# Graph layer: normalised neighbour and edge sums, two-layer MLP, residual add

A Trainium2 kernel in raw Bass, and a series of changes to it. Each change is traced through the code, then its result is given.

The main path works in `DTS` rounds of up to two 128-node tiles. In round `j` the tensor engine counts source nodes with `count(j, u)` and the scalar engine moves the counts out of PSUM with `copy_counts`, with `count` waiting on `copied` so that it stays at most two steps ahead. One round later the tensor engine multiplies those counts with the three parts of `h` and adds the edge rows through one-hot windows, all into `sum_ps[m % 2]`; edge rows arrive through four slots ordered by `edges_in` and `edges_done`. Another round later `copy_agg`, `hidden`, `relu`, `rows` and `add_rows` apply the two weight matrices and add `x_sb`, each handing over to the next by a semaphore. If `flag_i` is set, a slower second path recomputes the sums and the output.

## The inputs

The reference program's inputs, by name, type and shape:

~~~text
x: float32 [6250, 64]
src: int32 [206250]
dst: int32 [206250]
edge_attr_64: float32 [206250, 64]
L0_gnn_W1: float32 [64, 128]
L0_gnn_b1: float32 [128]
L0_gnn_W2: float32 [128, 64]
L0_gnn_b2: float32 [64]
~~~

## The kernel

This version passes the check below. Parts that the changes do not touch are left out, as marked.

~~~python
import numpy as np
import concourse.bass as bass
from concourse import mybir
from contextlib import ExitStack
def build_gnn_layer(nc, x, src, dst, edge, w1, b1, w2, b2, out):
    f32, i32, bf16 = mybir.dt.float32, mybir.dt.int32, mybir.dt.bfloat16
    ALU = mybir.AluOpType
    ACT = mybir.ActivationFunctionType
    AX = mybir.AxisListType
    P = 128
    N, F = x.shape
    E = dst.shape[0]
    HID = w1.shape[1]
    EPS = 1e-5
    NT = -(-N // P)
    NLAST = N - (NT - 1) * P
    SLOTS = 64
    LAST = NT // 2
    DTS = LAST + 1
    HALF = 56
    assert NT % 2 == 1 and 2 * HALF >= NLAST and HALF % 8 == 0
    ROWP, STEP = 125, 66
    PER = E // ROWP
    PR = PER // STEP
    ROWS = ROWP * PR
    assert ROWS * STEP == E
    CK, KK, W = 18, 2, 24
    CHUNK = P * KK
    RANGE = CK * CHUNK
    SLOT_EDGES = 4
    TILES_E = CK * KK
    BATCH = 32
    HI = 50
    FAR_NODE = -1.0
    def steps_of(j):
        return 16 if j < LAST else HALF // 8
    def step_index(j, u):
        return 16 * j + u
    def batches_of(j):
        return 4 if j < LAST else 2
    def batch_pairs(j, b):
        return BATCH if j < LAST or b == 0 else HALF - BATCH
    def batch_end(n):
        if n < 4 * LAST:
            return 4 * n + 3
        return 16 * LAST + (3 if n == 4 * LAST else HALF // 8 - 1)
    def tiles_in(j):
        return 2 if j < LAST else 1
    def share(number, first, last, turn):
        if not first <= turn <= last:
            return range(0)
        n, t = last - first + 1, turn - first
        return range(number * t // n, number * (t + 1) // n)
    h_dram = nc.dram_tensor("h_rows", (P * NT, F), f32, kind="Internal").ap()
    comb_dram = nc.dram_tensor("comb_rows", (E + SLOTS, 2), i32, kind="Internal").ap()
    ctx = ExitStack()
    with ctx:
        def sb(name, shape, dt=f32):
            return ctx.enter_context(nc.sbuf_tensor(name, shape, dt))
        def ps(name, shape, dt=f32):
            return ctx.enter_context(nc.psum_tensor(name, shape, dt))
        def sem(name):
            return ctx.enter_context(nc.semaphore(name))
# ... lines 64 to 159 left out
        SLICES = 2
        CUTS = [NT * s // SLICES for s in range(SLICES + 1)]
# ... lines 162 to 179 left out
        edges_in = [sem(f"edges_in{b}") for b in range(SLOT_EDGES)]
        edges_done, sums_done = sem("edges_done"), sem("sums_done")
        agg_copied, hid_made, relu_made = sem("agg_copied"), sem("hid_made"), sem("relu_made")
        rows_made, rows_added = sem("rows_made"), sem("rows_added")
        rows_out = [sem("rows_out0"), sem("rows_out1")]
        far_found, worst_made, worst_turned, flag_made = (
            sem("far_found"), sem("worst_made"), sem("worst_turned"), sem("flag_made"))
        def bc(ap, shape):
            return ap.to_broadcast(shape)
        with nc.Block() as block:
            def x_slice_dmas(s):
                return (CUTS[s] < NT - 1) + (CUTS[s + 1] == NT)
            @block.sync
            def _(sp):
                sp.dma_start(dst_sb[:, 0:PER], dst.rearrange("(p e) -> p e", e=PER)).then_inc(dst_in, 16)
                with nc.allow_non_contiguous_dma(reason="the first dst of each following row"):
                    sp.dma_start(dst_sb[0:ROWP - 1, PER:PER + 1],
                                 dst[PER:E].rearrange("(p e) -> p e", e=PER)[:, 0:1]).then_inc(dst_in, 16)
# ... lines 198 to 200 left out
                for s in range(SLICES):
                    lo, hi = CUTS[s], CUTS[s + 1]
                    full = min(hi, NT - 1)
                    sp.dma_start(x_sb[:, lo:full, :],
                                 x[lo * P:full * P, :].rearrange("(t p) f -> p t f", p=P)).then_inc(x_in[s], 16)
                    if hi == NT:
                        sp.wait_ge(x_zero, 1)
                        sp.dma_start(x_sb[0:NLAST, NT - 1, :], x[(NT - 1) * P:N, :]).then_inc(x_in[s], 16)
                sp.wait_ge(const_made, 1)
                sp.dma_start(comb_dram[E:E + SLOTS, :], pad_sb[:, :].bitcast(i32)).then_inc(comb_out, 16)
                sp.wait_ge(comb_made, 3)
                sp.dma_start(comb_dram[0:E, :].rearrange("(p e) w -> p (e w)", p=ROWP),
                             comb_sb.bitcast(i32)).then_inc(comb_out, 16)
                sp.dma_start(w1_sb[0:F, :], w1[:, :]).then_inc(w_in, 16)
                sp.dma_start(w1_sb[F:2 * F, :], w1[:, :]).then_inc(w_in, 16)
                sp.dma_start(w2_sb[:, :], w2[:, :]).then_inc(w_in, 16)
                sp.dma_start(b1_col[:, :], b1[:].rearrange("(p o) -> p o", o=1)).then_inc(w_in, 16)
                sp.dma_start(b2_all[:, :], b2[:].rearrange("(o f) -> o f", o=1).to_broadcast([P, F])).then_inc(w_in, 16)
                def load_edges(t, first):
                    if t >= SLOT_EDGES:
                        sp.wait_ge(edges_done, t - SLOT_EDGES + 1)
                    for c in range(0, CK, CK // 2):
                        sp.dma_start(edges[t % SLOT_EDGES][:, c:c + CK // 2, :],
                                     edge[bass.ds(first + c * CHUNK, RANGE // 2), :].rearrange(
                                         "(c p k) f -> p c (k f)", p=P, k=KK)).then_inc(edges_in[t % SLOT_EDGES], 16)
                def load_dst_rows(j, h, first):
                    sp.dma_start(dst_rows[j % 2][h * CK:(h + 1) * CK, :],
                                 dst[bass.ds(first, RANGE)].rearrange("(c e) -> c e", e=CHUNK)
                                 ).then_inc(dst_rows_in[j % 2], 16)
                def store_rows(f):
                    sp.wait_ge(rows_added, f + 1)
                    if f < LAST:
                        sp.dma_start(out[2 * f * P:(2 * f + 2) * P, :].rearrange("(h p) f -> p h f", p=P),
                                     o_sb[f % 2][:, :, :]).then_inc(rows_out[f % 2], 16)
                    else:
                        sp.dma_start(out[2 * f * P:N, :], o_sb[f % 2][0:NLAST, 0, :]).then_inc(rows_out[f % 2], 16)
                sp.wait_ge(comb_made, 3)
                for j in range(DTS):
                    if j < LAST:
                        sp.wait_ge(r0_made, j + 1)
                        _, firsts = nc.values_load_multi_w_load_instructions(
                            r0_i[0:1, 2 * j:2 * j + 2], engines=[mybir.EngineType.SP], min_val=0, max_val=E - RANGE,
                            skip_runtime_bounds_check_because="held to the last range of edges")
                    else:
                        firsts = [E - RANGE]
                    if j >= 2:
                        sp.wait_ge(rel_made, j - 1)
                    for h in range(tiles_in(j)):
                        load_dst_rows(j, h, firsts[h])
                    for h in range(tiles_in(j)):
                        load_edges(2 * j + h, firsts[h])
                    if j == 1:
                        sp.wait_ge(h_made, SLICES)
                        sp.dma_start(h_dram.rearrange("(t p) f -> p t f", p=P), h_sb[:, :, :]).then_inc(h_out, 16)
                    if j >= 2:
                        store_rows(j - 2)
                store_rows(DTS - 2)
                store_rows(DTS - 1)
                sp.wait_ge(h_out, 16)
                sp.wait_ge(rows_out[0], 16 * (LAST // 2 + 1))
                sp.wait_ge(rows_out[1], 16 * ((LAST + 1) // 2))
            @block.scalar
            def _(act):
# ... lines 264 to 278 left out
                act.wait_ge(h_made, SLICES)
                nc.scalar.copy(h_parts[:, :, 0, :], h_sb[:, :, :]).then_inc(part_made, 1)
                def take_part(part):
                    act.wait_ge(rest_made, part)
                    nc.scalar.copy(h_parts[:, :, part, :], sq_sb).then_inc(part_made, 1)
                def take_codes(j):
                    act.wait_ge(turned, j + 1)
                    if j >= 2:
                        act.wait_ge(hots_made, 4 * (j - 1))
                    nc.scalar.copy(codes[j % 2][:, :, :, :],
                                   bc(codes_ps.rearrange("p (c i o) -> p c i o", c=2, o=1), [P, 2, P, 2])
                                   ).then_inc(codes_made, 1)
                def take_rel(j):
                    act.wait_ge(rel_turned, j + 1)
                    if j >= 2:
                        act.wait_ge(e_hots, 2 * (j - 1))
                    used = tiles_in(j) * CK
                    nc.scalar.copy(rel_sb[j % 2][:, :, :, :].rearrange("p h c k -> p k (h c)")[:, :, 0:used],
                                   rel_ps.rearrange("p (k r) -> p k r", k=KK)[:, :, 0:used]).then_inc(rel_copied, 1)
                def copy_agg(f):
                    act.wait_ge(sums_done, f + 1)
                    act.wait_ge(edges_done, min(2 * f + 2, NT))
                    if f >= 1:
                        act.wait_ge(hid_made, f)
                    cols = 2 * P if f < LAST else 2 * HALF
                    nc.scalar.copy(agg_sb[:, 0:cols], sum_ps[f % 2][:, 0:cols]).then_inc(agg_copied, 1)
                def relu(f):
                    act.wait_ge(hid_made, f + 1)
                    act.wait_ge(w_in, 80)
                    if f >= 1:
                        act.wait_ge(rows_made, f)
                    cols = 2 * P if f < LAST else 2 * HALF
                    nc.scalar.activation(hid_sb[:, 0:cols], hid_ps[:, 0:cols], ACT.Relu,
                                         bias=b1_col[:, 0:1]).then_inc(relu_made, 1)
                def copy_counts(j, u):
                    g = step_index(j, u)
                    act.wait_ge(counted, g + 1)
                    half = P if j < LAST else HALF
                    nc.scalar.copy(
                        counts[j % 2][:, :, 0:2 * half].rearrange("p s (h i) -> p h s i", h=2)[:, :, :, 8 * u:8 * u + 8],
                        count_ps[g % 2][:, :, 0:8 * NT].rearrange("p h (i s) -> p h s i", s=NT)).then_inc(copied, 1)
                take_codes(0)
                for j in range(DTS + 1):
                    f = j - 2
                    if f >= 0:
                        copy_agg(f)
                    for u in range(steps_of(j) if j < DTS else 0):
                        copy_counts(j, u)
                        if u == 1 and f >= 0:
                            relu(f)
                        if j == 0 and u == 3:
                            take_part(1)
                        if j == 0 and u == 10:
                            take_part(2)
                        if u == min(7, steps_of(j) - 1):
                            take_rel(j)
                        if u == 9 and j + 1 < DTS:
                            take_codes(j + 1)
                relu(DTS - 2)
                copy_agg(DTS - 1)
                relu(DTS - 1)
            @block.gpsimd
            def _(pool):
                steps = [0]
                def chain(instruction):
                    steps[0] += 1
                    instruction.then_inc(pool_step, 1)
                    pool.wait_ge(pool_step, steps[0])
                def table(ap, pattern, base, by_partition=0):
                    return nc.gpsimd.iota(ap, pattern, base=base, channel_multiplier=by_partition,
                                          allow_small_or_imprecise_dtypes=True)
                nc.gpsimd.memset(pad_sb[:, 0:1], 0.0)
                chain(nc.gpsimd.memset(pad_sb[:, 1:2], FAR_NODE))
                nc.gpsimd.memset(rp_f[:, :], float(E))
                nc.gpsimd.memset(r0_f[:, :], float(E - RANGE))
                nc.gpsimd.memset(ones_b[:, :], 1.0)
                table(iota_lo[:, :], [[1, P]], 0)
# ... lines 356 to 361 left out
                chain(table(node_f[:, :], [[P, NT + 1]], 0, 1))
                nc.gpsimd.tensor_scalar(node_f[:, NT:NT + 1], node_f[:, NT:NT + 1], float(HALF - P), None, ALU.add)
                chain(nc.gpsimd.affine_select(out=wide[:, :], in_=ones[:, :], compare_op=ALU.is_equal, fill=0.0,
                                              base=P - 1, pattern=[[-1, 2 * P]], channel_multiplier=1))
                chain(nc.gpsimd.tensor_copy(ident_b[:, :], ident))
                pool.sem_inc(const_made, 1)
                def edge_tables():
                    last_shift = float(NLAST - (31 * 4 + 16))
                    nc.gpsimd.tensor_scalar(tile_base[:, :], iota_p[0:2 * CK, :], float(CK), None, ALU.is_ge)
                    nc.gpsimd.tensor_scalar(low_row[:, 0, :], low_raw[:, 0:CK], 0.0, float(P - W), ALU.max, ALU.min)
                    chain(nc.gpsimd.tensor_scalar(low_row[:, 1, :], low_raw[:, 0:CK], last_shift, 0.0, ALU.add, ALU.max))
                    nc.gpsimd.tensor_scalar(tile_base[:, :], tile_base[:, :], float(P), None, ALU.mult)
                    chain(nc.gpsimd.tensor_scalar(low_row[:, 1, :], low_row[:, 1, :], float(P - W), None, ALU.min))
                    for v in range(2):
                        last = nc.gpsimd.tensor_tensor(
# ... lines 377 to 381 left out
                def gather_rows(j):
                    if j >= 2:
                        pool.wait_ge(below_made, j - 1)
                    for h in range(tiles_in(j)):
                        t = 2 * j + h
                        nc.gpsimd.indirect_dma_start(
                            out=g2[j % 2][:, h, :], out_offset=None, in_=dst.rearrange("(r e) -> r e", e=STEP),
                            in_offset=bass.IndirectOffsetOnAxis(ap=row_i[:, t:t + 1], axis=0)).then_inc(rows_in[j % 2], 16)
                def find_below(j):
                    n = tiles_in(j)
                    pool.wait_ge(rows_in[j % 2], 32 * (j // 2) + 16 * n)
                    if j >= 2:
                        pool.wait_ge(cnt_made, j - 1)
                    for h in range(n):
                        last = nc.gpsimd.tensor_scalar(below[j % 2][:, h, :], g2[j % 2][:, h, :],
                                                       node_f[:, 2 * j + h:2 * j + h + 1], None, ALU.is_lt)
                    last.then_inc(below_made, 1)
                def place_ranges(j):
                    n = tiles_in(j)
# ... lines 401 to 403 left out
                    if j < LAST:
                        nc.gpsimd.tensor_scalar(r0_f[0:1, 2 * j:2 * j + n], rp_f[0:1, 2 * j:2 * j + n],
                                                float(E - RANGE), None, ALU.min).then_inc(r0_set, 1)
                    nc.gpsimd.tensor_copy(ell_idx[j % 2][:, 0:n], rp_f[:, 2 * j:2 * j + n]).then_inc(idx_made, 1)
                    if j < LAST:
                        pool.wait_ge(r0_set, j + 1)
                        nc.gpsimd.tensor_copy(r0_i[0:1, 2 * j:2 * j + n], r0_f[0:1, 2 * j:2 * j + n]).then_inc(r0_made, 1)
                    else:
                        pool.wait_ge(shift_made, 1)
                        nc.gpsimd.tensor_copy(ell_idx[j % 2][0:HALF, 1:2], shift_f[0:HALF, :]).then_inc(idx_made, 1)
                def gather_slots(j):
                    pool.wait_ge(idx_made, j + 1 + (j == LAST))
# ... lines 416 to 424 left out
                def make_rel(j):
                    n = tiles_in(j)
                    pool.wait_ge(dst_rows_in[j % 2], 32 * (j // 2) + 16 * n)
                    if j >= 2:
                        pool.wait_ge(rel_turned, j - 1)
                    nc.gpsimd.tensor_scalar(rel_rows[j % 2][0:n * CK, :], dst_rows[j % 2][0:n * CK, :],
                                            float(2 * j * P), tile_base[0:n * CK, 0:1],
                                            ALU.subtract, ALU.subtract).then_inc(rel_made, 1)
                def rest_of_h(part):
                    whole = h_sb[:, :, :] if part == 0 else sq_sb
                    pool.wait_ge(part_made, part + 1)
                    if part:
                        pool.wait_ge(rest_made, part)
                    nc.gpsimd.tensor_tensor(sq_sb, whole, h_parts[:, :, part, :], ALU.subtract).then_inc(rest_made, 1)
                pool.wait_ge(rows_made_idx, 1)
                gather_rows(0)
# ... lines 441 to 461 left out
            def _(dve):
                steps = [0]
                def chain(instruction):
                    steps[0] += 1
                    instruction.then_inc(dve_step, 1)
                    dve.wait_ge(dve_step, steps[0])
                def per_node(ap, s):
                    count = CUTS[s + 1] - CUTS[s]
                    return bc(ap[:, CUTS[s]:CUTS[s + 1]].rearrange("p (t o) -> p t o", o=1), [P, count, F])
                def subtract_mean(s):
                    at = slice(CUTS[s], CUTS[s + 1])
                    dve.wait_ge(x_in[s], 16 * x_slice_dmas(s))
                    chain(nc.vector.tensor_reduce(mean[:, at], x_sb[:, at, :], AX.X, ALU.add))
                    chain(nc.vector.tensor_scalar(mean[:, at], mean[:, at], 1.0 / F, None, ALU.mult))
                    nc.vector.tensor_tensor(h_sb[:, at, :], x_sb[:, at, :], per_node(mean, s),
                                            ALU.subtract).then_inc(mean_sub, 1)
                def variance(s):
                    at = slice(CUTS[s], CUTS[s + 1])
                    dve.wait_ge(squared, s + 1)
                    nc.vector.tensor_reduce(var[:, at], sq_sb[:, at, :], AX.X, ALU.add).then_inc(var_made, 1)
                def normalize():
                    dve.wait_ge(std_made, 1)
                    chain(nc.vector.reciprocal(rstd[:, :], std[:, :]))
                    for s in range(SLICES):
                        part = h_sb[:, CUTS[s]:CUTS[s + 1], :]
                        nc.vector.scalar_tensor_tensor(out=part, in0=part, scalar=0.0, in1=per_node(rstd, s),
                                                       op0=ALU.max, op1=ALU.mult).then_inc(h_made, 1)
# ... lines 489 to 496 left out
                    def against(out_ap, table_ap, values, width, op):
                        return nc.vector.tensor_tensor(
                            out_ap.rearrange("p (k w) -> p k w", w=width),
                            bc(table_ap.rearrange("p (o w) -> p o w", o=1), [ROWP, PR, width]),
                            bc(values[:, :, :], [ROWP, PR, width]), op)
# ... lines 502 to 504 left out
                def split_src():
                    dve.wait_ge(src_in, 16)
                    nc.vector.tensor_scalar(hi_i, src_sb, 7, 1, ALU.logical_shift_right,
                                            ALU.logical_shift_left).then_inc(split_made, 1)
                    nc.vector.tensor_scalar(lo_i, src_sb, P - 1, None, ALU.bitwise_and).then_inc(split_made, 1)
                def take_rows():
                    dve.wait_ge(rows_found, 1)
                    chain(nc.vector.tensor_scalar(row_base[:, :], row_ps, -1.0, 0.0, ALU.add, ALU.max))
                    nc.vector.tensor_copy(row_i[:, :], row_base[:, :]).then_inc(rows_made_idx, 1)
                    dve.wait_ge(rows_made_idx, 1)
                    chain(nc.vector.tensor_scalar(row_base[:, :], row_base[:, :], float(STEP), None, ALU.mult))
                def count_below(j):
                    n = tiles_in(j)
                    dve.wait_ge(below_made, j + 1)
                    nc.vector.tensor_reduce(cnt[j % 2][:, 0:n], below[j % 2][:, 0:n, :], AX.X, ALU.add).then_inc(cnt_made, 1)
                def set_pointers(j):
                    n = tiles_in(j)
                    dve.wait_ge(cnt_made, j + 1)
                    nc.vector.tensor_tensor(rp_f[:, 2 * j:2 * j + n], cnt[j % 2][:, 0:n], row_base[:, 2 * j:2 * j + n],
                                            ALU.add).then_inc(rp_made, 1)
                def match(j):
# ... lines 526 to 530 left out
                    for h in range(2):
                        at = slice(h * SLOTS, (h + 1) * SLOTS)
                        col = 2 * j + h
                        last = nc.vector.scalar_tensor_tensor(out=hi_m[j % 2][:, at], in0=nodes[:, at],
                                                              scalar=node_f[:, col:col + 1], in1=his[:, at],
                                                              op0=ALU.not_equal, op1=ALU.add)
                    last.then_inc(matched, 1)
                def hots(j, b):
                    n = 4 * j + b
# ... lines 540 to 544 left out
                    def one(out_ap, table_ap, which, width):
                        return nc.vector.tensor_tensor(
                            out_ap.rearrange("p i (a t) -> p i a t", t=2),
                            bc(table_ap.rearrange("p (o a t) -> p o a t", o=1, t=2), [P, pairs, width // 2, 2]),
                            bc(codes[j % 2][:, which, first:first + pairs, :].rearrange("p i (o t) -> p i o t", o=1),
                               [P, pairs, width // 2, 2]), ALU.is_equal)
                    one(lo_hot[n % 2][:, 0:pairs, :], iota_lo[:, :], 0, P)
                    one(hi_hot[n % 2][:, 0:pairs, :], iota_hi[:, :], 1, HI).then_inc(hots_made, 1)
                def edge_hots(m, h):
                    dve.wait_ge(rel_copied, m + 1)
                    t = 2 * m + h
                    if m >= 1:
                        dve.wait_ge(edges_done, t - 1)
                    nc.vector.tensor_tensor(
                        e_hot[h][:, :, :].rearrange("p (c k) w -> p c k w", k=KK),
                        bc(win_tab[:, m // LAST, :, :].rearrange("p c (o w) -> p c o w", o=1), [P, CK, KK, W]),
                        bc(rel_sb[m % 2][:, h, :, :].rearrange("p c (k o) -> p c k o", o=1), [P, CK, KK, W]),
                        ALU.is_equal).then_inc(e_hots, 1)
                def add_rows(f):
                    n = tiles_in(f)
                    dve.wait_ge(rows_made, f + 1)
                    if f == 0:
                        dve.wait_ge(bias_added, 1)
                    if f >= 2:
                        dve.wait_ge(rows_out[f % 2], 16 * (f // 2))
                    nc.vector.tensor_tensor(o_sb[f % 2][:, 0:n, :],
                                            out_ps[:, 0:n * F].rearrange("p (h f) -> p h f", f=F),
                                            x_sb[:, 2 * f:2 * f + n, :], ALU.add).then_inc(rows_added, 1)
                def limits():
                    nc.vector.memset(far_t[:, 0:1], float(SLOTS))
# ... lines 575 to 597 left out
                def make_flag():
                    dve.wait_ge(worst_turned, 1)
                    chain(nc.vector.tensor_reduce(flag_f[:, :], worst_ps[0:1, :], AX.X, ALU.max))
                    chain(nc.vector.tensor_scalar(flag_f[:, :], flag_f[:, :], 0.0, 1.0, ALU.max, ALU.min))
                    nc.vector.tensor_copy(flag_i[:, :], flag_f[:, :]).then_inc(flag_made, 1)
# ... lines 603 to 617 left out
                dve.wait_ge(const_made, 3)
                for j in range(DTS):
                    for b in range(batches_of(j)):
                        hots(j, b)
                        if b == 0 and j >= 1:
                            edge_hots(j - 1, 0)
                        if b == 1 and j >= 1:
                            edge_hots(j - 1, 1)
                        if b == 1 and j + 1 < DTS:
                            match(j + 1)
                        if b == 1 and j >= 2:
                            add_rows(j - 2)
                        if b == 3 and j == LAST - 2:
                            dve.wait_ge(shifted, 1)
                            nc.vector.tensor_copy(shift_f[0:P - HALF, :], shift_ps[0:P - HALF, :]).then_inc(shift_made, 1)
                        if b == (2 if j + 2 < LAST else 0) and j + 2 < DTS:
                            count_below(j + 2)
                        if b == (3 if j + 2 < LAST else 1) and j + 2 < DTS:
                            set_pointers(j + 2)
                edge_hots(DTS - 1, 0)
                limits()
                how_far()
                add_rows(DTS - 2)
                make_flag()
                add_rows(DTS - 1)
            @block.tensor
            def _(pe):
                pe.wait_ge(first_made, 1)
                for k in range(PR):
                    nc.tensor.matmul(row_ps, l_hot[:, k * P:(k + 1) * P], a_eq[:, k * NT:(k + 1) * NT],
                                     start=(k == 0), stop=False, skip_group_check=True)
                for k in range(PR):
                    last = nc.tensor.matmul(row_ps, ones_b[0:ROWP, :], a_lt[:, k * NT:(k + 1) * NT],
                                            start=False, stop=(k == PR - 1), skip_group_check=True)
                last.then_inc(rows_found, 1)
                pe.wait_ge(const_made, 2)
                def turn_codes(j):
                    pe.wait_ge(matched, j + 1)
                    if j >= 1:
                        pe.wait_ge(codes_made, j)
                        pe.wait_ge(rel_copied, j)
                    los = ell[j % 2][:, :, :, :].rearrange("p h s w -> p (h s w)").bitcast(bf16)[:, 0::4]
                    nc.tensor.transpose(codes_ps[:, 0:P], los, ident_b[:, :])
                    nc.tensor.transpose(codes_ps[:, P:2 * P], hi_m[j % 2][:, :], ident_b[:, :]).then_inc(turned, 1)
                def turn_rel(j):
                    n = tiles_in(j) * CK
                    pe.wait_ge(rel_made, j + 1)
                    if j >= 1:
                        pe.wait_ge(rel_copied, j)
                    if j == LAST - 1:
                        pe.wait_ge(shift_made, 1)
                    for k in range(KK):
                        last = nc.tensor.transpose(rel_ps[:, k * 2 * CK:k * 2 * CK + n],
                                                   rel_rows[j % 2][0:n, k:CHUNK:KK], ident[0:n, 0:n])
                    last.then_inc(rel_turned, 1)
                def count(j, u):
                    g = step_index(j, u)
                    n = 4 * j + u // 4
                    if u % 4 == 0:
                        pe.wait_ge(hots_made, n + 1)
                    if g >= 2:
                        pe.wait_ge(copied, g - 1)
                    for i in range(8):
                        at = u % 4 * 8 + i
                        for h in range(2):
                            rows = slice(h * SLOTS, (h + 1) * SLOTS)
                            last = nc.tensor.matmul(count_ps[g % 2][:, h, i * NT:(i + 1) * NT],
                                                    lo_hot[n % 2][rows, at, :], hi_hot[n % 2][rows, at, 0:NT],
                                                    start=True, stop=True)
                    last.then_inc(counted, 1)
                def sum_cols(m):
                    return 2 * P if m < LAST else 2 * HALF
                parts = h_parts[:, :, :, :].rearrange("p s a f -> p s (a f)")
                def high_sums(m, his):
                    cols = sum_cols(m)
                    for s in his:
                        nc.tensor.matmul(sum_ps[m % 2][:, 0:cols], parts[:, s, 0:2 * F],
                                         counts[m % 2][:, s, 0:cols], start=(s == 0), stop=False,
                                         skip_group_check=True)
                def low_sums(m, his):
                    cols = sum_cols(m)
                    for s in his:
                        half = slice(s % 2 * F, s % 2 * F + F)
                        last = nc.tensor.matmul(sum_ps[m % 2][half, 0:cols], parts[:, s, 2 * F:3 * F],
                                                counts[m % 2][:, s, 0:cols], start=False, stop=False,
                                                skip_group_check=True)
                    return last
                def edge_sums(m, h, tiles):
                    t = 2 * m + h
                    for i in tiles:
                        c, k = i // KK, i % KK
                        if i == 0:
                            pe.wait_ge(edges_in[t % SLOT_EDGES], 32 * (t // SLOT_EDGES + 1))
                            pe.wait_ge(e_hots, t + 1)
                        low = h * P + lows[m // LAST][c]
                        half = slice(k * F, (k + 1) * F)
                        last = nc.tensor.matmul(sum_ps[m % 2][half, low:low + W],
                                                edges[t % SLOT_EDGES][:, c, k * F:(k + 1) * F], e_hot[h][:, i, :],
                                                start=False, stop=False, skip_group_check=True)
                        if i == TILES_E - 1:
                            last.then_inc(edges_done, 1)
                raw = [31 * (c // 4) + 8 * (c % 4) - 8 for c in range(CK)]
                lows = [[min(max(r, 0), P - W) for r in raw],
                        [min(max(r + NLAST - (31 * 4 + 16), 0), P - W) for r in raw]]
                def hidden(f):
                    cols = 2 * P if f < LAST else 2 * HALF
                    pe.wait_ge(agg_copied, f + 1)
                    if f >= 1:
                        pe.wait_ge(rows_added, f)
                    nc.tensor.matmul(hid_ps[:, 0:cols], w1_sb[:, :], agg_sb[:, 0:cols],
                                     start=True, stop=True).then_inc(hid_made, 1)
                def rows(f):
                    pe.wait_ge(relu_made, f + 1)
                    for h in range(tiles_in(f)):
                        n = P if f < LAST else NLAST
                        last = nc.tensor.matmul(out_ps[0:n, h * F:(h + 1) * F], hid_sb[:, h * P:h * P + n], w2_sb[:, :],
                                                start=True, stop=True)
                    last.then_inc(rows_made, 1)
                turn_codes(0)
                for j in range(DTS + 1):
                    m, f = j - 1, j - 2
                    for v in range(8):
                        for u in (2 * v, 2 * v + 1):
                            if j < DTS and u < steps_of(j):
                                count(j, u)
                        if f >= 0 and v == 0:
                            if f == 0:
                                pe.wait_ge(w_in, 80)
                            hidden(f)
                        if f >= 0 and v == 1:
                            rows(f)
                        if m >= 0:
                            if v == 0:
                                pe.wait_ge(copied, step_index(m, 0) + steps_of(m))
                                if m == 0:
                                    pe.wait_ge(part_made, 3)
                                if m >= 2:
                                    pe.wait_ge(agg_copied, m - 1)
                            if v % 2 == 0:
                                high_sums(m, share(NT, 0, 3, v // 2))
                            else:
                                last = low_sums(m, share(NT, 0, 3, v // 2))
                                if v == 7:
                                    last.then_inc(sums_done, 1)
                                if v // 4 < tiles_in(m):
                                    edge_sums(m, v // 4, share(TILES_E, v // 4 * 2, v // 4 * 2 + 1, v // 2))
                        if v == 3 and j < DTS:
                            turn_rel(j)
                        if v == 4 and j + 1 < DTS:
                            turn_codes(j + 1)
                        if j == LAST - 2 and v == 6:
                            pe.wait_ge(rp_made, DTS)
                            pe.wait_ge(codes_made, LAST)
                            nc.tensor.matmul(shift_ps[0:P - HALF, :], ident[:, HALF:P], rp_f[:, NT - 1:NT],
                                             start=True, stop=True).then_inc(shifted, 1)
                        if j == LAST and v == 4:
                            pe.wait_ge(r0_set, LAST)
                            pe.wait_ge(rel_copied, DTS)
                            nc.tensor.matmul(next_ps, next_a, rp_f[:, 0:NT], start=True, stop=False)
                            nc.tensor.matmul(next_ps, next_b, rp_f[:, 1:NT + 1], start=False, stop=True)
                            nc.tensor.matmul(base_ps, ones[0:1, 0:P], r0_f[0:1, :], start=True, stop=True
                                             ).then_inc(far_found, 1)
                pe.wait_ge(worst_made, 1)
                nc.tensor.transpose(worst_ps[0:1, :], worst[:, 0:1], ident).then_inc(worst_turned, 1)
                hidden(DTS - 1)
                rows(DTS - 1)
        anew = nc.values_load(flag_i[0:1, 0:1], min_val=0, max_val=1,
                              skip_runtime_bounds_check_because="made as 0 or 1")
        g_cleared, g_in, g_gath, g_hots, g_sums, g_adds, g_cols, g_turn = [
            sem(s) for s in ("g_cleared", "g_in", "g_gathered", "g_hot_made", "g_summed", "g_added", "g_col_made", "g_turn")]
        g_hid, g_relu, g_rows, g_out_made, g_out = [
            sem(s) for s in ("g_hid_made", "g_relu_made", "g_rows_made", "g_out_made", "g_out")]
        G_TILES = E // P
        G_TWICE = (G_TILES + 1) * P - E
        def col(ap, lo):
            return ap[bass.ds(lo, P)].rearrange("(p o) -> p o", o=1)
        def rows_in_tile(t):
            return P if t < NT - 1 else NLAST
        with nc.If(anew):
            with nc.Block() as block:
                @block.sync
                def _(sp):
                    def load(lo, n):
                        sp.wait_ge(g_adds, n * NT + 1)
                        sp.dma_start(g_dst[:, :], col(dst, lo)).then_inc(g_in, 16)
                        sp.dma_start(g_src[:, :], col(src, lo)).then_inc(g_in, 16)
                    with sp.Fori(0, G_TILES) as i:
                        load(i * P, i)
                    load(E - P, G_TILES)
                @block.scalar
                def _(act):
                    def load(lo, n):
                        act.wait_ge(g_adds, n * NT + 1)
                        act.dma_start(g_msg[:, 0, :], edge[bass.ds(lo, P), :]).then_inc(g_in, 16)
                    with act.Fori(0, G_TILES) as i:
                        load(i * P, i)
                    load(E - P, G_TILES)
                @block.gpsimd
                def _(pool):
                    def gather(n):
                        pool.wait_ge(g_in, n * 48 + 48)
                        pool.sem_inc(g_turn, 1)
                        nc.gpsimd.indirect_dma_start(
                            out=g_msg[:, 1, :], out_offset=None, in_=h_dram[:, :],
                            in_offset=bass.IndirectOffsetOnAxis(ap=g_src[:, 0:1], axis=0)).then_inc(g_gath, 16)
                    with pool.Fori(0, G_TILES) as i:
                        gather(i)
                    gather(G_TILES)
                @block.vector
                def _(dve):
                    def tile(n):
                        dve.wait_ge(g_in, n * 48 + 48)
                        nc.vector.tensor_copy(g_rel[:, :], g_dst[:, :]).then_inc(g_cols, 1)
                    def windows(n):
                        with dve.Fori(0, NT) as w:
# ... lines 833 to 838 left out
                            part = agg[0:F, bass.ds(w * P, P)]
                            nc.vector.tensor_tensor(part, part, sum_ps[0][0:F, 0:P], ALU.add).then_inc(g_adds, 1)
                    nc.vector.memset(g_far[:, :], 0.0).then_inc(g_cleared, 1)
                    dve.wait_ge(g_cleared, 1)
# ... lines 843 to 855 left out
                def _(pe):
                    def tile(n):
                        with pe.Fori(0, NT) as w:
                            pe.wait_ge(g_gath, n * 16 + 16)
                            pe.wait_ge(g_hots, n * NT + w + 1)
                            nc.tensor.matmul(sum_ps[0][0:F, 0:P], g_msg[:, 0, :], g_hot[:, :], start=True, stop=False)
                            nc.tensor.matmul(sum_ps[0][0:F, 0:P], g_msg[:, 1, :], g_hot[:, :],
                                             start=False, stop=True).then_inc(g_sums, 1)
                    with pe.Fori(0, G_TILES) as i:
                        tile(i)
                    tile(G_TILES)
            with nc.Block() as block:
                @block.tensor
                def _(pe):
                    for t in range(NT):
                        n = rows_in_tile(t)
                        if t >= 1:
                            pe.wait_ge(g_out_made, t)
                        nc.tensor.matmul(hid_ps[:, 0:n], w1_sb[0:F, :], agg[0:F, t * P:t * P + n],
                                         start=True, stop=True).then_inc(g_hid, 1)
                        pe.wait_ge(g_relu, t + 1)
                        nc.tensor.matmul(out_ps[0:n, 0:F], hid_sb[:, 0:n], w2_sb[:, :],
                                         start=True, stop=True).then_inc(g_rows, 1)
                @block.scalar
                def _(act):
                    for t in range(NT):
                        n = rows_in_tile(t)
                        act.wait_ge(g_hid, t + 1)
                        nc.scalar.activation(hid_sb[:, 0:n], hid_ps[:, 0:n], ACT.Relu,
                                             bias=b1_col[:, 0:1]).then_inc(g_relu, 1)
                @block.vector
                def _(dve):
                    for t in range(NT):
                        n = rows_in_tile(t)
                        dve.wait_ge(g_rows, t + 1)
                        if t >= 1:
                            dve.wait_ge(g_out, 16 * t)
                        nc.vector.tensor_tensor(o_sb[0][0:n, 0, :], out_ps[0:n, 0:F],
                                                x_sb[0:n, t, :], ALU.add).then_inc(g_out_made, 1)
                @block.sync
                def _(sp):
                    for t in range(NT):
                        n = rows_in_tile(t)
                        sp.wait_ge(g_out_made, t + 1)
                        sp.dma_start(out[t * P:t * P + n, :], o_sb[0][0:n, 0, :]).then_inc(g_out, 16)
                    sp.wait_ge(g_out, 16 * NT)
def kernel(**inputs):
# ... lines 903 to 907 left out
    for name in names:
        a = np.ascontiguousarray(inputs[name])
        arrays[f"in_{name}"] = a
        args.append(nc.dram_tensor(f"in_{name}", a.shape, mybir.dt.from_np(a.dtype), kind="ExternalInput").ap())
    args.append(nc.dram_tensor("out_0", inputs["x"].shape, mybir.dt.float32, kind="ExternalOutput").ap())
# ... lines 913 to 915 left out
~~~

## The check

Each version is built for the chip and then run in the instruction-level simulator with its race detector on. The run must end, and the outputs must be finite and agree with the reference within bounds. A version can fail by a data race (a PSUM bank conflict among them), a semaphore race, a deadlock, NaN or inf, wrong values, a read of memory that it has not written, or a refusal by the build. The simulator fills memory that was never written with NaN and refuses most reads of bytes that still belong to an earlier tile.

## Change 1, to the kernel above

~~~diff
--- before.py
+++ after.py
@@ -685,17 +685,13 @@
                                                     lo_hot[n % 2][rows, at, :], hi_hot[n % 2][rows, at, 0:NT],
                                                     start=True, stop=True)
                     last.then_inc(counted, 1)
-                def sum_cols(m):
-                    return 2 * P if m < LAST else 2 * HALF
-                parts = h_parts[:, :, :, :].rearrange("p s a f -> p s (a f)")
-                def high_sums(m, his):
-                    cols = sum_cols(m)
+                def sums(m, his):
+                    cols = 2 * P if m < LAST else 2 * HALF
+                    parts = h_parts[:, :, :, :].rearrange("p s a f -> p s (a f)")
                     for s in his:
-                        nc.tensor.matmul(sum_ps[m % 2][:, 0:cols], parts[:, s, 0:2 * F],
-                                         counts[m % 2][:, s, 0:cols], start=(s == 0), stop=False,
-                                         skip_group_check=True)
-                def low_sums(m, his):
-                    cols = sum_cols(m)
+                        last = nc.tensor.matmul(sum_ps[m % 2][:, 0:cols], parts[:, s, 0:2 * F],
+                                                counts[m % 2][:, s, 0:cols], start=(s == 0), stop=False,
+                                                skip_group_check=True)
                     for s in his:
                         half = slice(s % 2 * F, s % 2 * F + F)
                         last = nc.tensor.matmul(sum_ps[m % 2][half, 0:cols], parts[:, s, 2 * F:3 * F],
@@ -753,14 +749,12 @@
                                     pe.wait_ge(part_made, 3)
                                 if m >= 2:
                                     pe.wait_ge(agg_copied, m - 1)
-                            if v % 2 == 0:
-                                high_sums(m, share(NT, 0, 3, v // 2))
-                            else:
-                                last = low_sums(m, share(NT, 0, 3, v // 2))
-                                if v == 7:
-                                    last.then_inc(sums_done, 1)
-                                if v // 4 < tiles_in(m):
-                                    edge_sums(m, v // 4, share(TILES_E, v // 4 * 2, v // 4 * 2 + 1, v // 2))
+                            last = sums(m, share(NT, 0, 7, v))
+                            if v == 7:
+                                last.then_inc(sums_done, 1)
+                            edge_sums(m, 0, share(TILES_E, 1, 3, v))
+                            if tiles_in(m) == 2:
+                                edge_sums(m, 1, share(TILES_E, 4, 7, v))
                         if v == 3 and j < DTS:
                             turn_rel(j)
                         if v == 4 and j + 1 < DTS:
~~~

This change merges `high_sums` and `low_sums` into one `sums`, spreads it over all eight values of `v`, and moves the `edge_sums` shares to `v` 1 to 3 and 4 to 7. Two things are to be checked: whether the `start` matmul on `sum_ps[m % 2]` precedes every other accumulation into it, and whether `sums_done` and `edges_done` together still cover every matmul `copy_agg` reads.

`share(NT, 0, 7, v)` cuts 0 to `NT` into eight consecutive ranges, and the range at `v == 0` begins at `s = 0`. Inside `sums` the loop over `parts[:, s, 0:2 * F]` runs first, so the first matmul on `sum_ps[m % 2]` is the one with `start=(s == 0)` true, on all 128 partitions and `0:cols`. The second loop follows it; `edge_sums(m, 0, ...)` begins at `v == 1` and `edge_sums(m, 1, ...)` at `v == 4`. The Trainium skill, "TensorE: Matmul & The Clock Gate", states that matmuls start and complete in program order, so nothing accumulates ahead of the clear.

The 36 indices fall 12 to a turn at `v` 1 to 3 and 9 to a turn at `v` 4 to 7; index 35 posts `edges_done`. `sums_done` sits on the last matmul of `sums` at `v == 7`. For `f < LAST`, `copy_agg(f)` waits for `edges_done` at `2 * f + 2`, whose matmul follows every `sums` matmul. For `LAST` the single edge tile ends at `v == 3`, and `sums_done` covers the remaining turns. Both waits together cover the group.

Verdict: it passes the check.

Result: the version passed the check.

## Change 2, on top of change 1

~~~diff
--- before.py
+++ after.py
@@ -330,7 +330,7 @@
                             take_part(1)
                         if j == 0 and u == 10:
                             take_part(2)
-                        if u == min(7, steps_of(j) - 1):
+                        if u == 6:
                             take_rel(j)
                         if u == 9 and j + 1 < DTS:
                             take_codes(j + 1)
@@ -655,7 +655,6 @@
                     pe.wait_ge(matched, j + 1)
                     if j >= 1:
                         pe.wait_ge(codes_made, j)
-                        pe.wait_ge(rel_copied, j)
                     los = ell[j % 2][:, :, :, :].rearrange("p h s w -> p (h s w)").bitcast(bf16)[:, 0::4]
                     nc.tensor.transpose(codes_ps[:, 0:P], los, ident_b[:, :])
                     nc.tensor.transpose(codes_ps[:, P:2 * P], hi_m[j % 2][:, :], ident_b[:, :]).then_inc(turned, 1)
@@ -732,39 +731,40 @@
                 turn_codes(0)
                 for j in range(DTS + 1):
                     m, f = j - 1, j - 2
-                    for v in range(8):
-                        for u in (2 * v, 2 * v + 1):
-                            if j < DTS and u < steps_of(j):
-                                count(j, u)
-                        if f >= 0 and v == 0:
+                    for u in range(16):
+                        if j < DTS and u < steps_of(j):
+                            count(j, u)
+                        if f >= 0 and u == 0:
                             if f == 0:
                                 pe.wait_ge(w_in, 80)
                             hidden(f)
-                        if f >= 0 and v == 1:
+                        if f >= 0 and u == 2:
                             rows(f)
                         if m >= 0:
-                            if v == 0:
+                            if u == 1:
                                 pe.wait_ge(copied, step_index(m, 0) + steps_of(m))
                                 if m == 0:
                                     pe.wait_ge(part_made, 3)
                                 if m >= 2:
                                     pe.wait_ge(agg_copied, m - 1)
-                            last = sums(m, share(NT, 0, 7, v))
-                            if v == 7:
-                                last.then_inc(sums_done, 1)
-                            edge_sums(m, 0, share(TILES_E, 1, 3, v))
+                            his = share(NT, 1, 15, u)
+                            if len(his):
+                                last = sums(m, his)
+                                if u == 15:
+                                    last.then_inc(sums_done, 1)
+                            edge_sums(m, 0, share(TILES_E, 4, 9, u))
                             if tiles_in(m) == 2:
-                                edge_sums(m, 1, share(TILES_E, 4, 7, v))
-                        if v == 3 and j < DTS:
+                                edge_sums(m, 1, share(TILES_E, 10, 15, u))
+                        if u == 6 and j < DTS:
                             turn_rel(j)
-                        if v == 4 and j + 1 < DTS:
+                        if u == 9 and j + 1 < DTS:
                             turn_codes(j + 1)
-                        if j == LAST - 2 and v == 6:
+                        if j == LAST - 2 and u == 13:
                             pe.wait_ge(rp_made, DTS)
                             pe.wait_ge(codes_made, LAST)
                             nc.tensor.matmul(shift_ps[0:P - HALF, :], ident[:, HALF:P], rp_f[:, NT - 1:NT],
                                              start=True, stop=True).then_inc(shifted, 1)
-                        if j == LAST and v == 4:
+                        if j == LAST and u == 8:
                             pe.wait_ge(r0_set, LAST)
                             pe.wait_ge(rel_copied, DTS)
                             nc.tensor.matmul(next_ps, next_a, rp_f[:, 0:NT], start=True, stop=False)
~~~

This change turns the tensor engine's eight-turn loop into sixteen single steps, moves `take_rel` to `u == 6`, and drops the `rel_copied` wait from `turn_codes`. Two things are to be checked: whether `take_rel(j)` has read `rel_ps` before `turn_codes(j + 1)` writes `codes_ps`, and whether the new shares issue each `sums` and `edge_sums` matmul once, after the `start` matmul on `sum_ps`.

The scalar engine's order in a full round is `copy_counts(j, 6)`, `take_rel(j)`, `copy_counts(j, 7)`. The tensor engine calls `turn_codes(j + 1)` at `u == 9`, behind `count(j, 9)`, which waits for `copied` at `16 * j + 8`. `copy_counts(j, 7)` posts that value, and ScalarE's queue is strict FIFO, so `rel_ps` has been read by then. `take_rel(j)` is itself served: `turn_rel(j)` follows `count(j, 6)`, which needs `copied` at `16 * j + 5`, while `16 * j + 7` is already posted.

`share(NT, 1, 15, u)` gives consecutive ranges from 0 to `NT`, so each `s` occurs once and `s = 0` is issued first, in the loop that carries `start=(s == 0)`. `edge_sums(m, 0, ...)` takes six of the 36 indices at each `u` from 4 to 9, `edge_sums(m, 1, ...)` six at each from 10 to 15, always after that step's `sums`. Matmuls complete in program order. Index 35 falls at `u == 9` and `u == 15`, and the range at `u == 15` is never empty, so `edges_done` and `sums_done` reach the values that `copy_agg` waits for.

Verdict: it passes the check.

Result: the version passed the check.

## Change 3, on top of change 2

~~~diff
--- before.py
+++ after.py
@@ -219,10 +219,9 @@
                 def load_edges(t, first):
                     if t >= SLOT_EDGES:
                         sp.wait_ge(edges_done, t - SLOT_EDGES + 1)
-                    for c in range(0, CK, CK // 2):
-                        sp.dma_start(edges[t % SLOT_EDGES][:, c:c + CK // 2, :],
-                                     edge[bass.ds(first + c * CHUNK, RANGE // 2), :].rearrange(
-                                         "(c p k) f -> p c (k f)", p=P, k=KK)).then_inc(edges_in[t % SLOT_EDGES], 16)
+                    sp.dma_start(edges[t % SLOT_EDGES][:, :, :],
+                                 edge[bass.ds(first, RANGE), :].rearrange("(c p k) f -> p c (k f)", p=P, k=KK)
+                                 ).then_inc(edges_in[t % SLOT_EDGES], 16)
                 def load_dst_rows(j, h, first):
                     sp.dma_start(dst_rows[j % 2][h * CK:(h + 1) * CK, :],
                                  dst[bass.ds(first, RANGE)].rearrange("(c e) -> c e", e=CHUNK)
@@ -324,7 +323,7 @@
                         copy_agg(f)
                     for u in range(steps_of(j) if j < DTS else 0):
                         copy_counts(j, u)
-                        if u == 1 and f >= 0:
+                        if u == 0 and f >= 0:
                             relu(f)
                         if j == 0 and u == 3:
                             take_part(1)
@@ -702,7 +701,7 @@
                     for i in tiles:
                         c, k = i // KK, i % KK
                         if i == 0:
-                            pe.wait_ge(edges_in[t % SLOT_EDGES], 32 * (t // SLOT_EDGES + 1))
+                            pe.wait_ge(edges_in[t % SLOT_EDGES], 16 * (t // SLOT_EDGES + 1))
                             pe.wait_ge(e_hots, t + 1)
                         low = h * P + lows[m // LAST][c]
                         half = slice(k * F, (k + 1) * F)
@@ -723,6 +722,8 @@
                                      start=True, stop=True).then_inc(hid_made, 1)
                 def rows(f):
                     pe.wait_ge(relu_made, f + 1)
+                    if f >= 1:
+                        pe.wait_ge(rows_added, f)
                     for h in range(tiles_in(f)):
                         n = P if f < LAST else NLAST
                         last = nc.tensor.matmul(out_ps[0:n, h * F:(h + 1) * F], hid_sb[:, h * P:h * P + n], w2_sb[:, :],
~~~

This change loads each edge tile with one DMA and halves the `edges_in` threshold, calls `relu` one step earlier, and adds a `rows_added` wait to `rows`. Two things are to be checked: whether the `edges_in` threshold equals what `load_edges` has added once tile `t` has landed, and whether the waits in `relu`, `hidden` and `rows` can all be met in their new order.

`load_edges` now issues one DMA per tile over `bass.ds(first, RANGE)`, the same rows that the two halves covered, and adds 16 to `edges_in[t % SLOT_EDGES]`. Tile `t` is load number `t // SLOT_EDGES + 1` of its slot, so the sum after it lands is `16 * (t // SLOT_EDGES + 1)`, which is what `edge_sums` waits for. Tile `t + 4` cannot add to the count early: its load waits for `edges_done` at `t + 1`, posted at index 35 of tile `t`.

In round `j` the scalar engine issues `copy_agg(f)`, `copy_counts(j, 0)` and then `relu(f)`. `hidden(f)` follows `count(j, 0)`, which needs `copied` at `16 * j - 1`, all from the previous round. `hidden(f)` then needs `agg_copied` at `f + 1`, posted ahead of `relu(f)`, and `rows_added` at `f`, from `add_rows(f - 1)` in the previous round. With `hid_made` posted, `relu(f)` needs `rows_made` at `f`, from the previous `rows`. `rows(f)` gets `relu_made`, and its added wait repeats a value that `hidden(f)` has already waited for on this queue. Every wait is met.

Verdict: it passes the check.

Result: the version passed the check.

## Change 4, on top of change 2

~~~diff
--- before.py
+++ after.py
@@ -324,13 +324,13 @@
                         copy_agg(f)
                     for u in range(steps_of(j) if j < DTS else 0):
                         copy_counts(j, u)
-                        if u == 1 and f >= 0:
+                        if u == 0 and f >= 0:
                             relu(f)
                         if j == 0 and u == 3:
                             take_part(1)
                         if j == 0 and u == 10:
                             take_part(2)
-                        if u == 6:
+                        if u == min(7, steps_of(j) - 1):
                             take_rel(j)
                         if u == 9 and j + 1 < DTS:
                             take_codes(j + 1)
~~~

This change calls `relu(f)` after the first `copy_counts` of a round instead of the second, and calls `take_rel(j)` at `u == 7` in full rounds instead of `u == 6`. Two things are to be checked: whether `hidden(f)` can run while the scalar engine waits in `relu(f)`, and whether `take_rel(j)` has finished reading `rel_ps` before `turn_codes(j + 1)` writes `codes_ps`.

`hidden(f)` follows `count(j, 0)`, which needs `copied` at `16 * j - 1`, a value from the previous round. Its wait on `agg_copied` is met by `copy_agg(f)`, ahead of `relu(f)` on the scalar engine, and `rows_added` at `f` comes from `add_rows(f - 1)` one round earlier. `relu(f)` at `u == 0` is served.

In full rounds the scalar engine now issues `copy_counts(j, 7)`, `take_rel(j)`, `copy_counts(j, 8)`. `turn_codes(j + 1)` stands behind `count(j, 9)`, whose wait on `copied` at `16 * j + 8` is met by `copy_counts(j, 7)`, one instruction before `take_rel(j)`. Its own waits are `matched`, from the vector engine, and `codes_made` at `j + 1`, from `take_codes(j)`, which is older still. The kernel above made `turn_codes` wait on `rel_copied` too. Its transposes touch nothing else that `take_rel` uses, so that wait kept the two apart in one PSUM bank; the version this starts from has dropped it. Already at `j = 0` the transpose into `codes_ps` can run while `take_rel(0)` reads `rel_ps`: two engines in one bank, unordered.

Verdict: it fails with a data race.

Result: the version failed with a data race.

~~~text
PsumBankConflict: PSUM bank conflict (core 0): PE WRITE(turn_ps) and the earlier Activation READ(turn_ps) both use PSUM bank 7, partitions 0-31, and nothing orders them: the earlier instruction is Activation instruction #18 and engine PE is only synchronized with Activation instructions through #17. Two engines may not access one 2048-byte PSUM bank within the same 32-partition quadrant at the same time, reads included and whether or not their bytes overlap (here partitions 0-127 on Activation and 0-127 on PE): the bank is one single-ported RAM per partition and the hardware does not arbitrate. On trn2 the NEFF runs to completion and NRT reports TRAINIUM_NC_ERROR_TYPE_PSUM_COLLISION (NRT_EXEC_COMPLETED_WITH_ERR, code 1004), a colliding read can return corrupted data and a colliding Activation or DVE write is mostly dropped; measured for every pairing of a PE write, an Activation read or write and a DVE read or write in one block, clean across quadrants and across banks. Order the two with a semaphore wait, or put them on different banks. (neuron-cc's scheduler fences such pairs, in a pass concourse does not run; Tile serializes the accesses to each PSUM bank.)
[cut]
~~~

## Change 5, to the kernel above

~~~diff
--- before.py
+++ after.py
@@ -707,7 +707,7 @@
                     for i in tiles:
                         c, k = i // KK, i % KK
                         if i == 0:
-                            pe.wait_ge(edges_in[t % SLOT_EDGES], 32 * (t // SLOT_EDGES + 1))
+                            pe.wait_ge(edges_in[t % SLOT_EDGES], 16 * (t // SLOT_EDGES + 1))
                             pe.wait_ge(e_hots, t + 1)
                         low = h * P + lows[m // LAST][c]
                         half = slice(k * F, (k + 1) * F)
~~~

This change lowers the `edges_in` threshold in `edge_sums` from 32 to 16 per use of a slot and leaves `load_edges` as it is. Two things are to be checked: whether the `edges_done` wait in `load_edges` keeps a slot from being refilled while `edge_sums` reads it, and whether the `edges_in` wait ensures that all of tile `t` has landed in `edges[t % SLOT_EDGES]`.

`load_edges(t, first)` waits for `edges_done` at `t - SLOT_EDGES + 1` before it writes slot `t % SLOT_EDGES`. That value is posted at index 35 of tile `t - 4`, the slot's previous user, and matmuls complete in program order. The refill cannot overtake the reads.

The loop `for c in range(0, CK, CK // 2)` runs for `c` 0 and 9 and issues two DMAs, each adding 16 to the same semaphore, so a landed tile adds 32. For tile 0 `edge_sums` now waits for `edges_in[0]` at 16. The Trainium skill, "DMA: Bandwidth & Descriptors", says that a DMA's count comes from engines that finish independently, and that two DMAs in flight on one semaphore can fill each other's count. Sixteen can thus be reached with one half landed or with parts of both. The wait stands only at `i == 0`, yet indices 18 to 35 read chunks 9 to 17, the second half, with no further wait on `edges_in`. Tile 4 then asks for 32, which tile 0's two DMAs already supply. The wait on tile 0 comes first, and it already admits rows that have not landed.

Verdict: it fails with a semaphore race.

Result: the version failed with a semaphore race.

~~~text
SemaphoreRace: PE (I-4262) waits for semaphore $148 edges_in0 >= 16, which can be met by SP (I-86) (incremented it to 16) and also by SP (I-93) (incremented it to 32): on hardware the wait may pass after either.
~~~
